# A change to a kernel

A Trainium2 kernel in raw Bass. Each change is traced through the code before it is run; then its result is given, and at the end why.

## The inputs

From the reference program:

~~~python
kernel_name = 'mk_dlrm_tower_d1_rec_r8_751ce1'
~~~

The reference program's inputs, by name, type and shape:

~~~text
dense_ctx: float32 [512, 16]
ids: int32 [512, 40]
tbl_0: float32 [12500, 32]
tbl_1: float32 [125000, 32]
tbl_2: float32 [12500, 32]
tbl_3: float32 [12500, 32]
tbl_4: float32 [1000, 32]
tbl_5: float32 [1000, 32]
tbl_6: float32 [125000, 32]
tbl_7: float32 [125000, 32]
tbl_8: float32 [1000, 32]
tbl_9: float32 [1000, 32]
tbl_10: float32 [125000, 32]
tbl_11: float32 [1250, 32]
tbl_12: float32 [1250, 32]
tbl_13: float32 [1250, 32]
tbl_14: float32 [1250, 32]
tbl_15: float32 [12500, 32]
tbl_16: float32 [12500, 32]
tbl_17: float32 [1250, 32]
tbl_18: float32 [125000, 32]
tbl_19: float32 [1250, 32]
tbl_20: float32 [12500, 32]
tbl_21: float32 [1250, 32]
tbl_22: float32 [125000, 32]
tbl_23: float32 [125000, 32]
tbl_24: float32 [1250, 32]
tbl_25: float32 [1000, 32]
tbl_26: float32 [1000, 32]
tbl_27: float32 [1250, 32]
tbl_28: float32 [1000, 32]
tbl_29: float32 [1250, 32]
tbl_30: float32 [1250, 32]
tbl_31: float32 [1250, 32]
tbl_32: float32 [1000, 32]
tbl_33: float32 [1250, 32]
tbl_34: float32 [1000, 32]
tbl_35: float32 [1000, 32]
tbl_36: float32 [1250, 32]
tbl_37: float32 [1000, 32]
tbl_38: float32 [1000, 32]
tbl_39: float32 [1250, 32]
W_top1: float32 [416, 512]
b_top1: float32 [512]
W_top2: float32 [512, 256]
b_top2: float32 [256]
W_top3: float32 [256, 1]
L0_rec_wq0: float32 [1, 40, 32]
L0_rec_wk0: float32 [1, 40, 32]
L0_rec_wv0: float32 [1, 40, 32]
L0_rec_cw0: float32 [1, 1600, 200]
L0_rec_wq1: float32 [1, 200, 32]
L0_rec_wk1: float32 [1, 40, 32]
L0_rec_wv1: float32 [1, 40, 32]
L0_rec_cw1: float32 [1, 8000, 200]
~~~

## The kernel

This version passes the check below.

~~~python
B, F, K, G1 = 512, 40, 32, 200
DENSE, H1, H2 = 16, 512, 256
P = 128
GROUPS = P // K
BLOCKS = B // P
TILES = B // GROUPS
BLOCK_TILES = P // GROUPS
HALF_TILES = 16
HALVES = TILES // HALF_TILES
HALF_ROWS = HALF_TILES * GROUPS
PAIRS0 = F * F
CHUNKS = 4
CHUNK_F = F // CHUNKS
SCALED = (3, 8, 8, 8)
PIECES = (0, 8, 16, 24, 32, 40)
NP = len(PIECES) - 1
FREED = tuple(next(i for i in range(NP) if PIECES[i + 1] >= (c + 1) * CHUNK_F) + 1 for c in range(CHUNKS))
TCHUNKS = -(-PAIRS0 // P)
TGROUP = 4
TGROUPS = -(-TCHUNKS // TGROUP)
HG = G1 // 2
WAYS = 6
FRONT_WAYS = 4
A0, A1, R0, V0 = range(FRONT_WAYS)
A, V = range(WAYS - FRONT_WAYS)
AHEAD = 2
RING = 2 * BLOCK_TILES
REGION0_F = 32
ROUND_F = 16
ROUNDS = -(-F // ROUND_F)
LOTS = (17, 23)
EARLY_SUM = slice(CHUNK_F, 3 * CHUNK_F)
WITH_GATHER = [BLOCK_TILES * i - 1 for i in range(1, BLOCKS - 1)]
def opens_half(n):
    return isinstance(n, int) and 0 < n < TILES and n % HALF_TILES == 0
def sums_half(n):
    return isinstance(n, int) and n > 1 and n % HALF_TILES == 1
def turns_rows(n):
    return opens_half(n) and n // HALF_TILES % 2 == 1 and n // (2 * HALF_TILES) + 1 < BLOCKS
def by_vector(n):
    if not isinstance(n, int):
        return (1,)
    if n == TILES - 1 or opens_half(n):
        return (0, 1, 2)
    return (0, 1) if n in WITH_GATHER else (1,)
def sum_pe(n):
    return 30 if opens_half(n) else 35
def build(nc, dram, out):
    from contextlib import ExitStack
    import concourse.bass as bass
    from concourse import mybir
    fp32 = mybir.dt.float32
    ALU = mybir.AluOpType
    ACT = mybir.ActivationFunctionType
    X = mybir.AxisListType.X
    with ExitStack() as ctx:
        def sb(name, shape, dt=fp32):
            return ctx.enter_context(nc.sbuf_tensor(name, shape, dt))
        def bank(name):
            return ctx.enter_context(nc.psum_tensor(name, [P, 512], fp32))
        def sem(name):
            return ctx.enter_context(nc.semaphore(name))
        ident = sb("ident", [P, P])
        group_sel = sb("group_sel", [P, GROUPS])
        fold = sb("fold", [P, HALF_ROWS])
        ids_sb = sb("ids_sb", [P, BLOCKS, F], mybir.dt.int32)
        field_w = sb("field_w", [P, WAYS, F])
        wq1 = sb("wq1", [P, G1])
        idle = sb("idle", [P, 1])
        cw0 = sb("cw0", [P, TCHUNKS, G1])
        cw1 = sb("cw1", [HG, 2, F, G1])
        rows = sb("rows", [P, F, K])
        emb = sb("emb", [P, RING + AHEAD, F])
        ways0 = [sb(f"ways0_{i}", [P, FRONT_WAYS, F]) for i in range(2)]
        ways1 = [sb(f"ways1_{i}", [P, WAYS - FRONT_WAYS, F]) for i in range(2)]
        ends = [sb(f"ends{i}", [P, 2, 2]) for i in range(2)]
        x0_pad = sb("x0_pad", [P, TCHUNKS * P])
        x0 = x0_pad[:, 0:PAIRS0].rearrange("p (g f) -> p g f", f=F)
        x0t = sb("x0t", [P, TCHUNKS, P])
        low0 = sb("low0", [P, F])
        sum0 = sb("sum0", [P, F])
        res = sb("res", [P, G1])
        r1 = sb("r1", [P, G1])
        low1 = sb("low1", [P, G1])
        part1 = low1
        x1 = [sb(f"x1_{i}", [P, F, G1]) for i in range(2)]
        inv1 = sb("inv1", [P, G1])
        vsel = sb("vsel", [P, 1288])
        pooled = sb("pooled", [P, 2, G1])
        pooled_t = sb("pooled_t", [HG, 2, F, GROUPS, HALF_TILES])
        z1 = sb("z1", [P, G1])
        early = z1
        zt = sb("zt", [HG, 4, B])
        b1 = sb("b1", [P, H1 // P])
        b2 = sb("b2", [P, H2 // P])
        w3 = sb("w3", [P, H2 // P])
        spare = x1[0][:, :, :].rearrange("p f g -> p (f g)")
        w1 = spare[0:HG, 0:4 * H1].rearrange("p (c n) -> p c n", c=4)
        w1d = spare[0:DENSE, 4 * H1:5 * H1]
        w2 = spare[:, 5 * H1:5 * H1 + 4 * H2].rearrange("p (c n) -> p c n", c=4)
        at = 5 * H1 + 4 * H2
        h1t = spare[:, at:at + 4 * B].rearrange("p (c n) -> p c n", c=4)
        dense_t = spare[0:DENSE, at + 6 * B:at + 7 * B]
        y_sb = spare[0:1, at + 7 * B:at + 8 * B]
        h2t = spare[:, at + 4 * B:at + 6 * B].rearrange("p (c n) -> p c n", c=2)
        turn = [bank("turn0"), bank("turn1")]
        res_bank = bank("res_bank")
        res_ps = res_bank[:, 0:G1]
        z0_ps = res_bank[0:HG, 256:256 + 2 * GROUPS].rearrange("p (c b) -> p c b", c=2)
        sum1 = [bank(f"sum1_{i}")[:, 0:G1] for i in range(2)]
        small = bank("small")
        top1 = small[:, 0:G1]
        top0 = small[:, 416:416 + F]
        rcp0 = small[:, 464:464 + F]
        pooled_ps = bank("pooled_ps")
        pooled_view = pooled_ps[:, :].rearrange("p (r g) -> p r g", r=2)
        pt_ps = pooled_ps[0:HG, :].rearrange("p (c r q) -> p c r q", c=2, r=2)
        misc = bank("misc")
        ids_in = sem("ids_in")
        loads_in = sem("loads_in")
        cw1_in = sem("cw1_in")
        mlp_in = sem("mlp_in")
        pads_cleared = sem("pads_cleared")
        ident_cleared = sem("ident_cleared")
        ident_ready = sem("ident_ready")
        sel_ready = sem("sel_ready")
        vsel_cleared = sem("vsel_cleared")
        rows_in = [sem(f"rows_in{i}") for i in range(ROUNDS)]
        emb_turned = sem("emb_turned")
        emb_ready = sem("emb_ready")
        ways0_ready = sem("ways0_ready")
        ways1_ready = sem("ways1_ready")
        scaled_ready = sem("scaled_ready")
        part1_ready = sem("part1_ready")
        total1_ready = sem("total1_ready")
        early_ready = sem("early_ready")
        outer_ready = sem("outer_ready")
        ends_ready = sem("ends_ready")
        low0_ready = sem("low0_ready")
        top0_ready = sem("top0_ready")
        shifted0 = sem("shifted0")
        exp0_ready = sem("exp0_ready")
        sum0_ready = sem("sum0_ready")
        rcp0_ready = sem("rcp0_ready")
        norm0_ready = sem("norm0_ready")
        weighed0 = sem("weighed0")
        turned0 = sem("turned0")
        x0t_ready = sem("x0t_ready")
        res_done = sem("res_done")
        res_copied = sem("res_copied")
        z0_summed = sem("z0_summed")
        z0_kept = sem("z0_kept")
        r1_ready = sem("r1_ready")
        low1_ready = sem("low1_ready")
        top1_ready = sem("top1_ready")
        terms_ready = sem("terms_ready")
        args_ready = sem("args_ready")
        exp1_ready = sem("exp1_ready")
        sum1_done = sem("sum1_done")
        inv1_ready = sem("inv1_ready")
        norm1_ready = [sem(f"norm1_ready{i}") for i in range(NP)]
        vsel_ready = sem("vsel_ready")
        pooled_done = sem("pooled_done")
        pooled_copied = sem("pooled_copied")
        pooled_turned = sem("pooled_turned")
        pooled_kept = sem("pooled_kept")
        z1_done = sem("z1_done")
        z1_copied = sem("z1_copied")
        z1_turned = sem("z1_turned")
        z1_kept = sem("z1_kept")
        h1_done = sem("h1_done")
        h1_ready = sem("h1_ready")
        h2_done = sem("h2_done")
        h2_ready = sem("h2_ready")
        y_done = sem("y_done")
        y_ready = sem("y_ready")
        stored = sem("stored")
        def need(eng, semaphore, count):
            if not isinstance(count, int) or count > 0:
                eng.wait_ge(semaphore, count)
        def tiles(eng, step, once):
            for n in range(-AHEAD, 0):
                step(n, n % 2)
            for half in range(HALVES):
                first = half * HALF_TILES
                step(first, 0)
                once(half, 0)
                step(first + 1, 1)
                once(half, 1)
                pairs = HALF_TILES // 2
                peeled = half == HALVES - 1
                with eng.Fori(1, pairs - peeled) as i:
                    step(first + 2 * i, 0)
                    step(first + 2 * i + 1, 1)
            step(TILES - 2, 0)
            step(TILES - 1, 1)
            step(TILES, 0)
            once(HALVES, 0)
            step(TILES + 1, 1)
            once(HALVES, 1)
        def stages(n):
            known = isinstance(n, int)
            return [not known or 0 <= n + ahead < TILES for ahead in (0, -1, -2, 1, 2)]
        def slot_of(m, half):
            return m % RING if isinstance(m, int) else m - half // 4 * RING
        block = ctx.enter_context(nc.Block())
        @block.sync
        def _(sp):
            sp.dma_start(ids_sb[:, :, :], dram["ids"].rearrange("(t p) f -> p t f", p=P)).then_inc(ids_in, 16)
            for g in range(GROUPS):
                at_g = slice(g * K, (g + 1) * K)
                sp.dma_start(field_w[at_g, :, :], dram["field_w"]).then_inc(loads_in, 16)
                sp.dma_start(wq1[at_g, :], dram["wq1"]).then_inc(loads_in, 16)
            full = PAIRS0 // P
            sp.dma_start(cw0[:, 0:full, :], dram["cw0"][0:full * P, :].rearrange("(c p) j -> p c j", p=P)).then_inc(loads_in, 16)
            sp.dma_start(cw0[0:PAIRS0 - full * P, full, :], dram["cw0"][full * P:PAIRS0, :]).then_inc(loads_in, 16)
            sp.dma_start(b1[:, :], dram["b1"]).then_inc(loads_in, 16)
            sp.dma_start(b2[:, :], dram["b2"]).then_inc(loads_in, 16)
            sp.dma_start(w3[:, :], dram["w3"]).then_inc(loads_in, 16)
            for c in range(2):
                sp.dma_start(cw1[:, c, :, :], dram["cw1"][:, c, :, :]).then_inc(cw1_in, 16)
            sp.wait_ge(pooled_done, NP * (TILES - 1))
            sp.dma_start(w1, dram["w1"][0:4 * HG, :].rearrange("(c p) n -> p c n", p=HG)).then_inc(mlp_in, 16)
            sp.dma_start(dense_t, dram["dense_t"]).then_inc(mlp_in, 16)
            sp.dma_start(w1d, dram["w1"][4 * HG:4 * HG + DENSE, :]).then_inc(mlp_in, 16)
            sp.dma_start(w2, dram["w2"].rearrange("(c p) n -> p c n", p=P)).then_inc(mlp_in, 16)
            sp.wait_ge(y_ready, 1)
            sp.dma_start(out, y_sb).then_inc(stored, 16)
            sp.wait_ge(stored, 16)
        LOADS = 16 * (2 * GROUPS + 2 + 3)
        @block.gpsimd
        def _(pool):
            pool.memset(ident[:, :], 0.0).then_inc(ident_cleared, 1)
            pool.wait_ge(ident_cleared, 1)
            pool.affine_select(out=ident[:, :], in_=ident[:, :], compare_op=ALU.not_equal, fill=1.0,
                               base=0, pattern=[[-1, P]], channel_multiplier=1).then_inc(ident_ready, 1)
            pool.memset(x0_pad[:, PAIRS0:], 0.0).then_inc(pads_cleared, 1)
            pool.memset(vsel[:, :], 0.0).then_inc(vsel_cleared, 1)
            pool.wait_ge(ids_in, 16)
            def gather(t, lo, hi):
                for f in range(lo, hi):
                    pool.indirect_dma_start(
                        out=rows[:, f, :], out_offset=None, in_=dram[f"tbl_{f}"],
                        in_offset=bass.IndirectOffsetOnAxis(ap=ids_sb[:, t, f:f + 1], axis=0),
                    ).then_inc(rows_in[f // ROUND_F], 16)
            gather(0, 0, F)
            pool.wait_ge(loads_in, LOADS)
            pool.wait_ge(sel_ready, 2)
            pool.wait_ge(vsel_cleared, 1)
            now = [0]
            def normalise(n, q, i):
                if i in by_vector(n):
                    return
                part = x1[q][:, PIECES[i]:PIECES[i + 1], :]
                pool.tensor_tensor(part, part, inv1[:, :].unsqueeze(1).to_broadcast([P, PIECES[i + 1] - PIECES[i], G1]),
                                   ALU.mult).then_inc(norm1_ready[i], 1)
            def gather_share(n, share):
                if not isinstance(n, int) or n >= TILES:
                    return
                half, second = n // HALF_TILES, n % HALF_TILES == 1
                if n <= 1:
                    t = 1
                    lo, hi = ((0, 8), (8, 16), (16, 24), (24, F))[n + AHEAD]
                elif half % 2 and second:
                    t = half // 2 + 2
                    lo, hi = 0, LOTS[0]
                elif half % 2 == 0 and n % HALF_TILES <= 1:
                    t = half // 2 + 1
                    lo, hi = (LOTS[1], F) if second else LOTS
                else:
                    return
                if t < BLOCKS:
                    if share == 0:
                        pool.wait_ge(emb_turned, F * t)
                    gather(t, lo + (hi - lo) * share // 4, lo + (hi - lo) * (share + 1) // 4)
            def times_e(dst, m, ways):
                at = slot_of(m, now[0])
                count = ways.stop - ways.start
                return pool.tensor_tensor(dst, emb[:, bass.ds(at, 1), :].to_broadcast([P, count, F]),
                                          field_w[:, ways, :], ALU.mult)
            def step(n, p):
                here, prev, done, back, front = stages(n)
                q = 1 - p
                if back:
                    need(pool, args_ready, CHUNKS * n)
                if front:
                    need(pool, weighed0, n + 1)
                    need(pool, ends_ready, 2 * (n + 1))
                    need(pool, top0_ready, n + 1)
                if prev:
                    need(pool, pooled_done, NP * (n - 1))
                    for lo, count, base in ((0, 8, 0), (8, 2, 8 * P)):
                        pool.tensor_tensor(
                            vsel[:, base:base + 132 * count].rearrange("p (i x) -> p i x", x=132)[:, :, 0:P]
                            .rearrange("p i (j c) -> p i j c", c=32)[:, :, :, 0:GROUPS],
                            ways1[q][:, V, 4 * lo:4 * (lo + count)].rearrange("p (i j) -> p i j", j=4)
                            .unsqueeze(3).to_broadcast([P, count, 4, GROUPS]),
                            group_sel[:, :].unsqueeze(1).unsqueeze(1).to_broadcast([P, count, 4, GROUPS]),
                            ALU.mult).then_inc(vsel_ready, 1)
                if isinstance(n, int) and (front or back):
                    newest = min(n + AHEAD, TILES - 1) // BLOCK_TILES
                    pool.wait_ge(emb_ready, ROUNDS * (newest + 1))
                if front:
                    times_e(ways0[p][:, :, :], n + 2, slice(0, FRONT_WAYS)).then_inc(ways0_ready, 1)
                if back:
                    need(pool, vsel_ready, 2 * n)
                if front:
                    pool.wait_ge(ways0_ready, n + 3)
                    need(pool, turned0, TGROUPS * (n + 2))
                    pool.tensor_tensor(x0, ways0[p][:, A0:A0 + 1, :].to_broadcast([P, F, F]),
                                       ways0[p][:, R0, :].unsqueeze(2).to_broadcast([P, F, F]),
                                       ALU.mult).then_inc(outer_ready, 1)
                elif back:
                    pool.memset(idle[:, :], 0.0)
                if back:
                    times_e(ways1[q][:, :, :], n + 1, slice(FRONT_WAYS, WAYS)).then_inc(ways1_ready, 1)
                if prev:
                    pool.wait_ge(inv1_ready, n)
                    normalise(n - 1, q, 0)
                    normalise(n - 1, q, 2)
                    normalise(n - 1, q, 3)
                gather_share(n, 0)
                gather_share(n, 1)
                if front:
                    pool.wait_ge(norm0_ready, n + 3)
                    pool.tensor_tensor(x0, x0, ways0[p][:, V0:V0 + 1, :].to_broadcast([P, F, F]),
                                       ALU.mult).then_inc(weighed0, 1)
                gather_share(n, 2)
                if prev:
                    normalise(n - 1, q, 4)
                gather_share(n, 3)
            def once(half, turn_no):
                now[0] = half
                if half % 2 and turn_no == 0 and half // 2 + 1 < BLOCKS:
                    pool.wait_ge(emb_ready, ROUNDS * (half // 2 + 2))
            tiles(pool, step, once)
        @block.vector
        def _(dve):
            dve.memset(cw0[PAIRS0 % P:P, TCHUNKS - 1, :], 0.0).then_inc(pads_cleared, 1)
            dve.wait_ge(ident_ready, 1)
            dve.tensor_reduce(group_sel[:, :], ident[:, :].rearrange("p (b k) -> p b k", k=K), X, ALU.add).then_inc(sel_ready, 1)
            dve.tensor_tensor(fold[:, :], ident[:, 0:HALF_ROWS], ident[:, HALF_ROWS:P], ALU.add).then_inc(sel_ready, 1)
            dve.wait_ge(loads_in, LOADS)
            def terms(n, p, c, lo=0, hi=CHUNK_F):
                if lo == 0:
                    need(dve, pooled_done, NP * (n - 2) + FREED[c])
                mid = CHUNK_F - SCALED[c]
                for f in range(c * CHUNK_F + lo, c * CHUNK_F + min(mid, hi)):
                    last = dve.scalar_tensor_tensor(out=x1[p][:, f, :], in0=r1[:, :], scalar=ways1[p][:, A, f:f + 1],
                                                    in1=top1, op0=ALU.mult, op1=ALU.subtract)
                if hi == CHUNK_F:
                    last.then_inc(terms_ready, 1)
            def shift(n, p, c):
                mid, hi = (c + 1) * CHUNK_F - SCALED[c], (c + 1) * CHUNK_F
                dve.wait_ge(scaled_ready, CHUNKS * n + c + 1)
                dve.tensor_tensor(x1[p][:, mid:hi, :], x1[p][:, mid:hi, :],
                                  top1.unsqueeze(1).to_broadcast([P, hi - mid, G1]), ALU.subtract).then_inc(args_ready, 1)
            def step(n, p):
                here, prev, done, back, front = stages(n)
                q = 1 - p
                if here:
                    dve.wait_ge(ways1_ready, n + 1)
                    terms(n, p, 0)
                    shift(n, p, 0)
                if prev:
                    dve.wait_ge(exp1_ready, CHUNKS * n)
                    dve.tensor_reduce(part1[:, :], x1[q][:, sum_pe(n - 1):F, :].rearrange("p f g -> p g f"), X,
                                      ALU.add).then_inc(part1_ready, 1)
                if here:
                    terms(n, p, 1)
                    shift(n, p, 1)
                if prev:
                    dve.wait_ge(sum1_done, n)
                    dve.wait_ge(part1_ready, n)
                    dve.tensor_tensor(part1[:, :], sum1[q], part1[:, :], ALU.add).then_inc(total1_ready, 1)
                if front:
                    dve.wait_ge(ways0_ready, n + 3)
                    dve.tensor_reduce(ends[p][:, 0, :], ways0[p][:, A0:A1 + 1, :], X, ALU.max).then_inc(ends_ready, 1)
                    dve.tensor_reduce(ends[p][:, 1, :], ways0[p][:, A0:A1 + 1, :], X, ALU.min).then_inc(ends_ready, 1)
                if prev:
                    dve.wait_ge(total1_ready, n)
                    for i in range(NP):
                        need(dve, norm1_ready[i], n - 1)
                    dve.reciprocal(inv1[:, :], part1[:, :]).then_inc(inv1_ready, 1)
                if front:
                    dve.wait_ge(ends_ready, 2 * (n + 3))
                    dve.tensor_scalar(low0[:, :], ways0[p][:, R0, :], ends[p][:, 1, 0:1], None, ALU.mult).then_inc(low0_ready, 1)
                if prev:
                    dve.wait_ge(inv1_ready, n)
                    for i in by_vector(n - 1):
                        piece = x1[q][:, PIECES[i]:PIECES[i + 1], :]
                        dve.tensor_tensor(piece, piece, inv1[:, :].unsqueeze(1)
                                          .to_broadcast([P, PIECES[i + 1] - PIECES[i], G1]),
                                          ALU.mult).then_inc(norm1_ready[i], 1)
                if front:
                    dve.wait_ge(low0_ready, n + 3)
                    dve.scalar_tensor_tensor(out=top0, in0=ways0[p][:, R0, :], scalar=ends[p][:, 0, 0:1], in1=low0[:, :],
                                             op0=ALU.mult, op1=ALU.max).then_inc(top0_ready, 1)
                if here:
                    terms(n, p, 2, 0, 1)
                if front:
                    dve.wait_ge(top0_ready, n + 3)
                    dve.wait_ge(outer_ready, n + 3)
                    dve.tensor_tensor(x0, x0, top0.unsqueeze(2).to_broadcast([P, F, F]),
                                      ALU.subtract).then_inc(shifted0, 1)
                if here:
                    terms(n, p, 2, 1)
                    shift(n, p, 2)
                if front:
                    dve.wait_ge(exp0_ready, n + 3)
                    dve.tensor_reduce(sum0[:, :], x0, X, ALU.add).then_inc(sum0_ready, 1)
                if here:
                    terms(n, p, 3, 0, 1)
                if front:
                    dve.wait_ge(sum0_ready, n + 3)
                    dve.reciprocal(rcp0, sum0[:, :]).then_inc(rcp0_ready, 1)
                if here:
                    terms(n, p, 3, 1)
                if front:
                    dve.wait_ge(rcp0_ready, n + 3)
                    dve.tensor_tensor(x0, x0, rcp0.unsqueeze(2).to_broadcast([P, F, F]),
                                      ALU.mult).then_inc(norm0_ready, 1)
                if back:
                    need(dve, terms_ready, CHUNKS * (n + 1))
                    need(dve, scaled_ready, CHUNKS * (n + 1))
                    dve.wait_ge(res_copied, n + 2)
                    dve.tensor_tensor(r1[:, :], res[:, :], wq1[:, :], ALU.mult).then_inc(r1_ready, 1)
                if here:
                    shift(n, p, 3)
                if back:
                    dve.wait_ge(r1_ready, n + 2)
                    dve.tensor_scalar(low1[:, :], r1[:, :], ends[q][:, 1, 1:2], None, ALU.mult).then_inc(low1_ready, 1)
                    dve.wait_ge(low1_ready, n + 2)
                    need(dve, args_ready, CHUNKS * (n + 1))
                    dve.scalar_tensor_tensor(out=top1, in0=r1[:, :], scalar=ends[q][:, 0, 1:2], in1=low1[:, :],
                                             op0=ALU.mult, op1=ALU.max).then_inc(top1_ready, 1)
                if here and sums_half(n):
                    dve.wait_ge(exp1_ready, CHUNKS * n + 3)
                    dve.tensor_reduce(early[:, :], x1[p][:, EARLY_SUM, :].rearrange("p f g -> p g f"), X,
                                      ALU.add).then_inc(early_ready, 1)
                if back:
                    dve.wait_ge(top1_ready, n + 2)
            tiles(dve, step, lambda half, turn_no: None)
        @block.scalar
        def _(act):
            act.wait_ge(loads_in, LOADS)
            def keep_rows(t, r):
                lo, hi = r * ROUND_F, min(F, (r + 1) * ROUND_F)
                act.wait_ge(emb_turned, F * t + hi)
                src = misc[:, 0:(hi - lo) * BLOCK_TILES].rearrange("p (f t) -> p t f", t=BLOCK_TILES)
                base = t % 2 * BLOCK_TILES
                if t == 2:
                    act.copy(emb[:, RING:RING + AHEAD, lo:hi], src[:, 0:AHEAD, :])
                act.copy(emb[:, base:base + BLOCK_TILES, lo:hi], src).then_inc(emb_ready, 1)
            for r in range(ROUNDS):
                keep_rows(0, r)
            now = [0]
            def scale(n, p, c):
                if c == 0:
                    act.wait_ge(r1_ready, n + 1)
                    act.wait_ge(ways1_ready, n + 1)
                need(act, pooled_done, NP * (n - 2) + FREED[c])
                for f in range((c + 1) * CHUNK_F - SCALED[c], (c + 1) * CHUNK_F):
                    last = act.activation(x1[p][:, f, :], r1[:, :], ACT.Copy, scale=ways1[p][:, A, f:f + 1])
                last.then_inc(scaled_ready, 1)
            def exp1(n, p, c):
                act.wait_ge(args_ready, CHUNKS * n + c + 1)
                part = x1[p][:, c * CHUNK_F:(c + 1) * CHUNK_F, :]
                act.activation(part, part, ACT.Exp).then_inc(exp1_ready, 1)
            def keep_turned0(n, g):
                if g == 0:
                    need(act, res_done, n)
                act.wait_ge(turned0, TGROUPS * n + g + 1)
                lo, hi = TGROUP * g, min(TGROUP * (g + 1), TCHUNKS)
                act.copy(x0t[:, lo:hi, :], turn[g % 2][:, 0:(hi - lo) * P].rearrange("p (c q) -> p c q", q=P)
                         ).then_inc(x0t_ready, 1)
            def step(n, p):
                here, prev, done, back, front = stages(n)
                if here:
                    scale(n, p, 1)
                if back:
                    keep_turned0(n + 1, 0)
                    keep_turned0(n + 1, 1)
                if here:
                    exp1(n, p, 0)
                if back:
                    keep_turned0(n + 1, 2)
                    keep_turned0(n + 1, 3)
                if done:
                    act.wait_ge(pooled_done, NP * (n - 1))
                    need(act, pooled_turned, n - 2)
                    act.copy(pooled[:, :, :], pooled_view[:, :, 0:G1]).then_inc(pooled_copied, 1)
                if here:
                    scale(n, p, 2)
                if here:
                    exp1(n, p, 1)
                if front:
                    act.wait_ge(shifted0, n + 3)
                    act.activation(x0, x0, ACT.Exp).then_inc(exp0_ready, 1)
                if done:
                    act.wait_ge(pooled_turned, n - 1)
                    if isinstance(n, int):
                        t = (n - 2) % HALF_TILES
                        spot = lambda v: v[:, :, :, t]
                        need(act, z1_done, (n - 2) // HALF_TILES)
                    else:
                        spot = lambda v: v[:, :, :, bass.ds(n - 2 - now[0] * HALF_TILES, 1)].rearrange("p c q o -> p c (q o)")
                        need(act, z1_done, now[0])
                    flat = pooled_t[:, :, :, :, :].rearrange("p c f b t -> p c (f b) t")
                    act.copy(spot(flat[:, :, 0:REGION0_F * GROUPS, :]), pt_ps[:, :, 0, :]).then_inc(pooled_kept, 1)
                    v = spot(flat[:, :, REGION0_F * GROUPS:F * GROUPS, :]).rearrange("p c (j x) -> p c j x", j=4)
                    act.copy(v, pt_ps[:, :, 1, :].rearrange("p c (j x) -> p c j x", j=4)[:, :, :, 0:8]).then_inc(pooled_kept, 1)
                if turns_rows(n):
                    keep_rows(n // (2 * HALF_TILES) + 1, 0)
                if here:
                    scale(n, p, 3)
                if back:
                    act.wait_ge(res_done, n + 2)
                    need(act, z0_summed, n + 1)
                    need(act, r1_ready, n + 1)
                    act.copy(res[:, :], res_ps).then_inc(res_copied, 1)
                if here:
                    exp1(n, p, 2)
                if turns_rows(n):
                    keep_rows(n // (2 * HALF_TILES) + 1, 1)
                if here:
                    exp1(n, p, 3)
                if back:
                    act.wait_ge(z0_summed, n + 2)
                    act.copy(zt[:, 0:2, bass.ds(GROUPS * (n + 1), GROUPS)], z0_ps).then_inc(z0_kept, 1)
                if turns_rows(n):
                    keep_rows(n // (2 * HALF_TILES) + 1, 2)
                if back:
                    scale(n + 1, 1 - p, 0)
            def once(half, turn_no):
                now[0] = half
                if half and turn_no:
                    act.wait_ge(z1_done, half)
                    need(act, z1_turned, half - 1)
                    act.copy(z1[:, :], misc[:, 0:G1]).then_inc(z1_copied, 1)
                    act.wait_ge(z1_turned, half)
                    dst = zt[:, 2:4, (half - 1) * HALF_ROWS:half * HALF_ROWS].rearrange("p c (t b) -> p c b t", b=GROUPS)
                    for c in range(2):
                        act.copy(dst[:, c], misc[0:HG, 256 + HALF_ROWS * c:256 + HALF_ROWS * (c + 1)]
                                 .rearrange("p (b t) -> p b t", t=HALF_TILES)).then_inc(z1_kept, 1)
            tiles(act, step, once)
            for m in range(H1 // P):
                act.wait_ge(h1_done, m + 1)
                act.activation(h1t[:, m, :], turn[m % 2][:, :], ACT.Relu, bias=b1[:, m:m + 1]).then_inc(h1_ready, 1)
            for m in range(H2 // P):
                act.wait_ge(h2_done, m + 1)
                act.activation(h2t[:, m, :], turn[m % 2][:, :], ACT.Relu, bias=b2[:, m:m + 1]).then_inc(h2_ready, 1)
            act.wait_ge(y_done, 1)
            act.copy(y_sb.rearrange("o (x g t) -> o x t g", g=GROUPS, t=BLOCK_TILES),
                     res_bank[0:1, :].rearrange("o (x t g) -> o x t g", g=GROUPS, t=BLOCK_TILES)).then_inc(y_ready, 1)
        @block.tensor
        def _(pe):
            pe.wait_ge(ident_ready, 1)
            pe.wait_ge(pads_cleared, 2)
            pe.wait_ge(sel_ready, 2)
            pe.wait_ge(loads_in, LOADS)
            def turn_rows(t, r):
                lo, hi = r * ROUND_F, min(F, (r + 1) * ROUND_F)
                pe.wait_ge(rows_in[r], 16 * (hi - lo) * (t + 1))
                need(pe, emb_ready, ROUNDS * t + r)
                if r == 0:
                    need(pe, z1_kept, 2 * (2 * t - 2))
                for f in range(lo, hi):
                    at_f = slice((f - lo) * BLOCK_TILES, (f - lo + 1) * BLOCK_TILES)
                    for g in range(GROUPS):
                        at_g = slice(g * K, (g + 1) * K)
                        last = pe.matmul(misc[at_g, at_f], rows[:, f, :],
                                         ident[:, at_g], start=True, stop=True)
                    last.then_inc(emb_turned, 1)
            for r in range(ROUNDS):
                turn_rows(0, r)
            def sums(n, p, c):
                if sums_half(n) and c in (1, 2):
                    if c == 2:
                        pe.wait_ge(early_ready, n // HALF_TILES)
                        pe.matmul(sum1[p], ident[:, :], early[:, :], start=False, stop=False)
                    return
                pe.wait_ge(exp1_ready, CHUNKS * n + c + 1)
                if c == 0:
                    need(pe, total1_ready, n - 1)
                count = sum_pe(n)
                hi = min(count, (c + 1) * CHUNK_F)
                for f in range(c * CHUNK_F, hi):
                    last = pe.matmul(sum1[p], ident[:, :], x1[p][:, f, :], start=f == 0, stop=f == count - 1)
                if c * CHUNK_F < hi == count:
                    last.then_inc(sum1_done, 1)
            def turn0(n, g):
                if g == 0:
                    pe.wait_ge(weighed0, n + 1)
                need(pe, x0t_ready, TGROUPS * n + g - 1)
                for c in range(TGROUP * g, min(TGROUP * (g + 1), TCHUNKS)):
                    last = pe.transpose(turn[g % 2][:, (c % TGROUP) * P:(c % TGROUP + 1) * P],
                                        x0_pad[:, c * P:(c + 1) * P], ident[:, :])
                last.then_inc(turned0, 1)
            def pool_k(n, q, i):
                if i == 0:
                    pe.wait_ge(vsel_ready, 2 * (n + 1))
                    need(pe, pooled_kept, 2 * n)
                pe.wait_ge(norm1_ready[i], n + 1)
                for f in range(PIECES[i], PIECES[i + 1]):
                    j, region = f % 4, f // REGION0_F
                    row, count = (f - REGION0_F * region) // 4, (REGION0_F, F - REGION0_F)[region] // 4
                    last = pe.matmul(pooled_ps[32 * j:32 * (j + 1), 256 * region:256 * region + G1],
                                     vsel[:, 32 * f:32 * (f + 1)], x1[q][:, f, :],
                                     start=row == 0, stop=row == count - 1)
                last.then_inc(pooled_done, 1)
            Z1_SLOTS = -(-2 * F // 3)
            SLOTS_IN = [(c, slot) for c in range(2) for slot in range(F)]
            def z1_part(half, part):
                lo, hi = part * Z1_SLOTS, min(2 * F, (part + 1) * Z1_SLOTS)
                if lo == 0:
                    pe.wait_ge(cw1_in, 32)
                    pe.wait_ge(pooled_kept, 2 * HALF_TILES * half)
                    need(pe, z1_kept, 2 * (half - 1))
                    pe.wait_ge(emb_ready, ROUNDS * min(BLOCKS, 1 + (half + 1) // 2))
                flat = pooled_t[:, :, :, :, :].rearrange("p c f b t -> p c f (b t)")
                for c, slot in SLOTS_IN[lo:hi]:
                    if slot < REGION0_F:
                        f = slot // 8 + 4 * (slot % 8)
                    else:
                        f = REGION0_F + (slot - REGION0_F) // 2 + 4 * (slot % 2)
                    side = slot % 2
                    last = pe.matmul(misc[HALF_ROWS * side:HALF_ROWS * (side + 1), 0:G1], flat[:, c, slot, :],
                                     cw1[:, c, f, :], start=c == 0 and slot < 2, stop=c == 1 and slot >= F - 2)
                if hi == 2 * F:
                    last.then_inc(z1_done, 1)
            def step(n, p):
                here, prev, done, back, front = stages(n)
                q = 1 - p
                if prev:
                    sums(n - 1, q, 3)
                if back:
                    turn0(n + 1, 0)
                    turn0(n + 1, 1)
                if done:
                    pool_k(n - 2, p, 4)
                if back:
                    turn0(n + 1, 2)
                    turn0(n + 1, 3)
                if back:
                    need(pe, z0_kept, n + 1)
                    for c in range(TCHUNKS):
                        if c % TGROUP == 0:
                            pe.wait_ge(x0t_ready, TGROUPS * (n + 1) + c // TGROUP + 1)
                        last = pe.matmul(res_ps, x0t[:, c, :], cw0[:, c, :], start=c == 0, stop=c == TCHUNKS - 1)
                    last.then_inc(res_done, 1)
                if here:
                    sums(n, p, 0)
                if done:
                    pe.wait_ge(pooled_copied, n - 1)
                    for c in range(2):
                        for r in range(2):
                            last = pe.transpose(pt_ps[:, c, r, :], pooled[:, r, c * HG:(c + 1) * HG], ident[:, :])
                    last.then_inc(pooled_turned, 1)
                if sums_half(n):
                    z1_part(n // HALF_TILES, 0)
                if turns_rows(n):
                    turn_rows(n // (2 * HALF_TILES) + 1, 0)
                if here:
                    sums(n, p, 1)
                if prev:
                    pool_k(n - 1, q, 0)
                    pool_k(n - 1, q, 1)
                    pool_k(n - 1, q, 2)
                if sums_half(n):
                    z1_part(n // HALF_TILES, 1)
                if turns_rows(n):
                    turn_rows(n // (2 * HALF_TILES) + 1, 1)
                if back:
                    pe.wait_ge(res_copied, n + 2)
                    for c in range(2):
                        last = pe.matmul(z0_ps[:, c, :], res[:, c * HG:(c + 1) * HG], group_sel[:, :], start=True, stop=True)
                    last.then_inc(z0_summed, 1)
                if here:
                    sums(n, p, 2)
                if prev:
                    pool_k(n - 1, q, 3)
                if sums_half(n):
                    z1_part(n // HALF_TILES, 2)
                if turns_rows(n):
                    turn_rows(n // (2 * HALF_TILES) + 1, 2)
            def z1_fold(half):
                pe.wait_ge(z1_copied, half)
                for c in range(2):
                    last = pe.matmul(misc[0:HG, 256 + HALF_ROWS * c:256 + HALF_ROWS * (c + 1)],
                                     z1[:, c * HG:(c + 1) * HG], fold[:, :], start=True, stop=True)
                last.then_inc(z1_turned, 1)
            def once(half, turn_no):
                if half and turn_no:
                    z1_fold(half)
            tiles(pe, step, once)
            pe.wait_ge(mlp_in, 64)
            pe.wait_ge(z1_kept, 2 * HALVES)
            pe.wait_ge(z0_kept, TILES)
            for m in range(H1 // P):
                need(pe, h1_ready, m - 1)
                cols = slice(m * P, (m + 1) * P)
                for c in range(4):
                    pe.matmul(turn[m % 2][:, :], w1[:, c, cols], zt[:, c, :], start=c == 0, stop=False)
                pe.matmul(turn[m % 2][:, :], w1d[:, cols], dense_t, start=False, stop=True).then_inc(h1_done, 1)
            pe.wait_ge(h1_ready, H1 // P)
            for m in range(H2 // P):
                for c in range(H1 // P):
                    last = pe.matmul(turn[m % 2][:, :], w2[:, c, m * P:(m + 1) * P], h1t[:, c, :],
                                     start=c == 0, stop=c == H1 // P - 1)
                last.then_inc(h2_done, 1)
            pe.wait_ge(h2_ready, H2 // P)
            for c in range(H2 // P):
                last = pe.matmul(res_bank[0:1, :], w3[:, c:c + 1], h2t[:, c, :], start=c == 0, stop=c == H2 // P - 1)
            last.then_inc(y_done, 1)
def kernel(**inputs):
    import numpy as np
    import concourse.bacc as bacc
    from concourse import mybir
    from concourse.bass_utils import run_bass_kernel_spmd
    a = {k: np.asarray(v) for k, v in inputs.items()}
    by_k = lambda name: a[name][0].T
    laid = {
        "ids": a["ids"],
        "field_w": np.stack([by_k(f"L0_rec_{w}") for w in ("wk0", "wk1", "wq0", "wv0", "wk1", "wv1")], axis=1),
        "wq1": by_k("L0_rec_wq1"),
        "cw0": a["L0_rec_cw0"][0].reshape(F, F, G1).transpose(1, 0, 2).reshape(PAIRS0, G1),
        "cw1": a["L0_rec_cw1"][0].reshape(F, 2, HG, G1).transpose(2, 1, 0, 3),
        "dense_t": a["dense_ctx"].reshape(BLOCKS, GROUPS, BLOCK_TILES, DENSE).transpose(3, 0, 2, 1).reshape(DENSE, B),
        "w1": a["W_top1"],
        "b1": a["b_top1"].reshape(H1 // P, P).T,
        "w2": a["W_top2"],
        "b2": a["b_top2"].reshape(H2 // P, P).T,
        "w3": a["W_top3"].reshape(H2 // P, P).T,
    }
    for f in range(F):
        laid[f"tbl_{f}"] = a[f"tbl_{f}"]
    laid = {k: np.ascontiguousarray(v) for k, v in laid.items()}
    nc = bacc.Bacc("TRN2", target_bir_lowering=False, num_devices=1)
    dram = {k: nc.dram_tensor(f"in_{k}", v.shape, mybir.dt.from_np(v.dtype), kind="ExternalInput").ap() for k, v in laid.items()}
    out = nc.dram_tensor("out", (B, 1), mybir.dt.float32, kind="ExternalOutput").ap()
    build(nc, dram, out.rearrange("b o -> o b"))
    r = run_bass_kernel_spmd(nc, [{f"in_{k}": v for k, v in laid.items()}], core_ids=[0])
    return r.results[0]["out"]
~~~

## The check

Each version is built for the chip and then run in the instruction-level simulator with its race detector on. The run must end, and the outputs must be finite and agree with the reference within bounds. A version can fail by a data race, a semaphore race, a deadlock, NaN or inf, wrong values, a read of memory that it has not written, or a refusal by the build. The simulator fills memory that was never written with NaN and refuses most reads of bytes that still belong to an earlier tile.

## Change 1, to the kernel above

~~~diff
--- before.py
+++ after.py
@@ -355,6 +355,10 @@
                 dve.wait_ge(scaled_ready, CHUNKS * n + c + 1)
                 dve.tensor_tensor(x1[p][:, mid:hi, :], x1[p][:, mid:hi, :],
                                   top1.unsqueeze(1).to_broadcast([P, hi - mid, G1]), ALU.subtract).then_inc(args_ready, 1)
+            def normalise(n, q, i):
+                part = x1[q][:, PIECES[i]:PIECES[i + 1], :]
+                dve.tensor_tensor(part, part, inv1[:, :].unsqueeze(1).to_broadcast([P, PIECES[i + 1] - PIECES[i], G1]),
+                                  ALU.mult).then_inc(norm1_ready[i], 1)
             def step(n, p):
                 here, prev, done, back, front = stages(n)
                 q = 1 - p
@@ -387,11 +391,7 @@
                     dve.tensor_scalar(low0[:, :], ways0[p][:, R0, :], ends[p][:, 1, 0:1], None, ALU.mult).then_inc(low0_ready, 1)
                 if prev:
                     dve.wait_ge(inv1_ready, n)
-                    for i in by_vector(n - 1):
-                        piece = x1[q][:, PIECES[i]:PIECES[i + 1], :]
-                        dve.tensor_tensor(piece, piece, inv1[:, :].unsqueeze(1)
-                                          .to_broadcast([P, PIECES[i + 1] - PIECES[i], G1]),
-                                          ALU.mult).then_inc(norm1_ready[i], 1)
+                    normalise(n - 1, q, by_vector(n - 1)[0])
                 if front:
                     dve.wait_ge(low0_ready, n + 3)
                     dve.scalar_tensor_tensor(out=top0, in0=ways0[p][:, R0, :], scalar=ends[p][:, 0, 0:1], in1=low0[:, :],
@@ -406,6 +406,9 @@
                 if here:
                     terms(n, p, 2, 1)
                     shift(n, p, 2)
+                if prev:
+                    for i in by_vector(n - 1)[1:]:
+                        normalise(n - 1, q, i)
                 if front:
                     dve.wait_ge(exp0_ready, n + 3)
                     dve.tensor_reduce(sum0[:, :], x0, X, ALU.add).then_inc(sum0_ready, 1)
@@ -494,7 +497,7 @@
                     scale(n, p, 2)
                 if here:
                     exp1(n, p, 1)
-                if front:
+                if front and not sums_half(n):
                     act.wait_ge(shifted0, n + 3)
                     act.activation(x0, x0, ACT.Exp).then_inc(exp0_ready, 1)
                 if done:
@@ -512,6 +515,9 @@
                     act.copy(v, pt_ps[:, :, 1, :].rearrange("p c (j x) -> p c j x", j=4)[:, :, :, 0:8]).then_inc(pooled_kept, 1)
                 if turns_rows(n):
                     keep_rows(n // (2 * HALF_TILES) + 1, 0)
+                if front and sums_half(n):
+                    act.wait_ge(shifted0, n + 3)
+                    act.activation(x0, x0, ACT.Exp).then_inc(exp0_ready, 1)
                 if here:
                     scale(n, p, 3)
                 if back:
@@ -667,8 +673,6 @@
                     pool_k(n - 1, q, 0)
                     pool_k(n - 1, q, 1)
                     pool_k(n - 1, q, 2)
-                if sums_half(n):
-                    z1_part(n // HALF_TILES, 1)
                 if turns_rows(n):
                     turn_rows(n // (2 * HALF_TILES) + 1, 1)
                 if back:
@@ -676,12 +680,13 @@
                     for c in range(2):
                         last = pe.matmul(z0_ps[:, c, :], res[:, c * HG:(c + 1) * HG], group_sel[:, :], start=True, stop=True)
                     last.then_inc(z0_summed, 1)
+                if sums_half(n):
+                    z1_part(n // HALF_TILES, 1)
+                    z1_part(n // HALF_TILES, 2)
                 if here:
                     sums(n, p, 2)
                 if prev:
                     pool_k(n - 1, q, 3)
-                if sums_half(n):
-                    z1_part(n // HALF_TILES, 2)
                 if turns_rows(n):
                     turn_rows(n // (2 * HALF_TILES) + 1, 2)
             def z1_fold(half):
~~~

### Trace

1. The hunks, in the diff's order.
   - Vector hunk 1: adds helper `normalise(n, q, i)`, touching `x1[q]`, `inv1`, `norm1_ready[i]`.
   - Vector hunk 2: after `inv1_ready` only `by_vector(n - 1)[0]` is normalised.
   - Vector hunk 3: the pieces `by_vector(n - 1)[1:]` move behind `shift(n, p, 2)`, before the `exp0_ready` wait.
   - Scalar hunks 4 and 5: where `sums_half(n)`, the Exp over `x0` moves behind the `pooled_kept` copies and before `scale(n, p, 3)`.
   - Tensor hunks 6 and 7: `z1_part(.., 1)` and `z1_part(.., 2)` move behind the `z0_summed` matmuls and ahead of `sums(n, p, 2)`. They touch bank `misc` and `z1_done`.

2. Which steps change on Vector? `by_vector` gives `(1,)` for a loop register and for ordinary integers, so `[1:]` is empty. It gives `(0, 1, 2)` for 16, 32, ..., 112 and 127, and `(0, 1)` for 31 and 63. The moved work is therefore in steps 17, 33, ..., 113, in step 128, and in steps 32 and 64. The engines still split the pieces alike, since Pool returns on `if i in by_vector(n)`. The operands are the same views as before. At n=128 `here` is false, so nothing lies between the pieces except skipped blocks.

3. Can the late pieces meet a new `inv1`? At step 17 the moved ops read `inv1` for tile 16. The next writer is the step 18 reciprocal, behind `need(dve, norm1_ready[i], n - 1)` = 17 for every piece. Counts start at tile 0, so 17 includes tile 16. Pool's next increment of `norm1_ready[0]` is behind `pool.wait_ge(inv1_ready, n)`, which that reciprocal feeds. The increments of the two engines stay ordered.

4. Can `x1[q]` be overwritten before the late pieces run? `scale(n + 1, 1 - p, 0)` waits for `pooled_done` at NP*(n-1)+2. At n=17 that is 82, which includes `pool_k(16, .., 1)`, itself behind `norm1_ready[1]` at 17. Piece 2 (fields 16 to 23) is next written by chunk 1 (needing piece 2 pooled, FREED[1]=3) and chunk 2 (FREED[2]=4). `pe.wait_ge(norm1_ready[i], n + 1)` closes it.

5. Does putting pieces 1 and 2 behind `shift(17, p, 2)` make a cycle? The shift waits for `scaled_ready` 71. Scalar's `scale(17, p, 2)` needs `pooled_done` 75+4=79, reached by `pool_k(15, .., 3)` in Tensor's step 16. Scalar's earlier wait `NP * (n - 1)` = 80 is met by `pool_k(15, .., 4)`, early in Tensor's step 17. The shifted `x0` on Vector waits for `outer_ready` 20. Pool needs `turned0` 4*19=76, made by `turn0(18, 3)`, also ahead of `pool_k(16, .., 1)`. No edge returns to the late pieces.

6. Does the late Exp make a cycle? At n=17 Scalar first waits for `pooled_turned` 16 and `z1_done` (15//16)=0. Tensor reaches that transpose after `sums(17, p, 0)`, which needs `exp1_ready` 69 and `total1_ready` 16; neither needs the Exp. Vector then gets `exp0_ready` 20 after its own moved pieces. The `x0` order remains `shifted0`, Exp, `exp0_ready`. `keep_rows` cannot fall in the same step, since `turns_rows` wants n%16==0. This closes.

7. Does the Tensor move block itself? `z1_part(1, 0)` stays where it was and waits for `pooled_kept` 32, which Scalar gives at step 17 before the moved Exp. Parts 1 and 2 now follow `pe.wait_ge(res_copied, n + 2)` = 19. Scalar's `res` copy comes after the Exp, whose `shifted0` 20 does not need Tensor past `turn0`. The accumulation in `misc` is still a contiguous set of its own group; `sums` writes `sum1[p]`, another bank. No deadlock.

8. What did the old place of part 2 order? `last.then_inc(z1_done, 1)` is on the last matmul of part 2. Previously `sums(n, p, 2)` was issued before that matmul. In a `sums_half` step that call does:
   `pe.wait_ge(early_ready, n // HALF_TILES)` and `pe.matmul(sum1[p], ident[:, :], early[:, :], ...)`.
   The buffer is an alias: `early = z1`. The Trainium skill's tensor engine page says matmuls start and complete in program order, so `z1_done` used to prove that `early` had been written and read. Now `z1_done` comes before the wait for `early_ready`.

9. Who writes `z1` after `z1_done`? Scalar, in `once(1, 1)` after step 17: `act.wait_ge(z1_done, half)`, `need(act, z1_turned, half - 1)` (0, skipped), then `act.copy(z1[:, :], misc[:, 0:G1])`. That is all [P, 200] of the same bytes Vector fills with `dve.tensor_reduce(early[:, :], ...)`.

10. Does some other Scalar wait in step 17 order the copy after Vector's `early`?
   - `exp1(17, p, 3)` waits for `args_ready` 72, from `shift(n, p, 3)`, before the reduce.
   - `scale(18, .., 0)` waits for `r1_ready` 19, issued before the reduce, for `ways1_ready` 19 from Pool, and for `pooled_done` 82 from `pool_k(16, .., 1)`, ahead of `sums(17, p, 2)`.
   - `z0_summed` 19 is ahead of `sums(17, p, 2)` as well.
   - Pool's `ways1` op for tile 18 is gated by `args_ready` 68 and `vsel_ready`, not by `early_ready`.
   No Scalar wait names `early_ready` or `sum1_done` 18. `total1_ready` does not gate this copy either.

11. Consequence at step 17: once `z1_done` reaches 1 and Scalar finishes its step, the copy into `z1` is unordered with Vector's write of `early` and with Tensor's read of it. Both are real cross-engine pairs on SBUF. A late `early` write could also corrupt what `z1_fold` reads, except that Tensor waits for `early_ready` 1 before `z1_fold(1)`; the copy itself still has no such guard. If the copy lands between the reduce and the matmul, the softmax sum of tile 17 is wrong as well. The pattern repeats at 33, ..., 113. At 129 `here` is false and no `early` exists.

12. Other effects of a later part 1: the `pooled_t` overwrite at step 18 still waits for `z1_done` 1 through `now[0]`, and `once(1, 1)` has already waited. This closes.

13. Weighing: the Vector and Scalar moves hold, no wait closes a ring, and no semaphore count changes. The missing order on the bytes shared by `early` and `z1` exists on every schedule, first at step 17. Wrong sums are only a possible later effect. The forecast is that the race detector reports the Scalar copy to `z1` against the `early` accesses.

Verdict before the run: it fails with a data race (chance of passing: 4 in 100).

### Result

The version failed with a data race.

~~~text
RaceCondition: Single-core race (core 0)
WRITE(z1) without proper synchronization with prior op READ(z1) which is PE instruction #2261, but this WRITE is only synchronized with PE instructions through #2260.
Prior Instruction I-8876 :  PE Matmult wait:S[early_ready]>=1 out=[dt.float32@sum1_1_set:[[512, 128], [1, 200]]] in=[dt.float32@z1_set:[[200, 128], [1, 200]], dt.float32@ident_set:[[128, 128], [1, 128]]] start_tensor_calc=False stop_tensor_calc=False tile_size=(128, 128) tile_position=(0, 0) 
Current Instruction I-5050 : ACT TensorCopy wait:S[z1_done]>=1 out=[dt.float32@z1_set:[[200, 128], [1, 200]]] in=[dt.float32@misc_set:[[512, 128], [1, 200]]]  update:S[z1_copied]++1
~~~

## Trying a fix

Steps 8 to 11 found this. PE #2261, waiting for `early_ready` >= 1, reads `z1`. Scalar's copy, waiting for `z1_done` >= 1, is ordered only through #2260. Scalar needs a signal from that matmul or a later one; one on the matmul itself keeps both `z1_part` calls where the change put them.

~~~diff
--- before.py
+++ after.py
@@ -135,4 +135,5 @@
         total1_ready = sem("total1_ready")
         early_ready = sem("early_ready")
+        early_summed = sem("early_summed")
         outer_ready = sem("outer_ready")
         ends_ready = sem("ends_ready")
@@ -544,4 +545,5 @@
                     act.wait_ge(z1_done, half)
                     need(act, z1_turned, half - 1)
+                    act.wait_ge(early_summed, min(half, HALVES - 1))
                     act.copy(z1[:, :], misc[:, 0:G1]).then_inc(z1_copied, 1)
                     act.wait_ge(z1_turned, half)
@@ -585,5 +587,5 @@
                     if c == 2:
                         pe.wait_ge(early_ready, n // HALF_TILES)
-                        pe.matmul(sum1[p], ident[:, :], early[:, :], start=False, stop=False)
+                        pe.matmul(sum1[p], ident[:, :], early[:, :], start=False, stop=False).then_inc(early_summed, 1)
                     return
                 pe.wait_ge(exp1_ready, CHUNKS * n + c + 1)
~~~

The copy now follows the matmul that reads `early`, and through `early_ready` also Vector's write. Only tiles 17 to 113 have an early sum, seven in all, so the cap at `HALVES - 1` keeps the last copy from waiting for an eighth. At step 17 the matmul needs `exp1_ready` 71, which Scalar gives before the new wait, so no ring forms. What remains is a second fault in the moved work that the race hid, which seems unlikely. Chance of passing: 91 in 100.

The patched version passed the check.

The run confirms that the added signal orders the copy, and that the cap at seven lets the last half finish; the patched version was not run on a chip. It cures the fault and keeps every hunk of the change. What it gives up is one Scalar wait per half on Tensor's read of `early`. A buffer of its own for `early` would also end the sharing, but SBUF room for it was not checked.

## Why change 1 failed

A semaphore proves only the work that completes up to its own increment. The Trainium skill's tensor engine page says that matmuls start and complete in program order, so an increment also covers the matmuls issued before it, but none issued after it. Before the change that order alone let one count guard the shared bytes.

A chip gives no more order than this. A copy that lands between Vector's reduce and the matmul puts wrong data into the sum of tile 17. A copy that lands before the reduce is overwritten before `z1_fold` reads it. How often either would happen was not measured.

The trace in hindsight. Steps 8 to 10 decided it: the alias, the increment that now precedes the read, and the search for another Scalar wait.

Step 11 is false in "except that Tensor waits for `early_ready` 1 before `z1_fold(1)`". That wait does not protect the copied values: if Scalar copies first, Vector's reduce overwrites them, and the wait makes the fold read after that overwrite. In the patched version the copy itself comes after the reduce, which closes this case too.

The recounted values 71, 79, 82, 76, 69, 32 and 19 agree with the code. The passing run supports steps 2 to 7 and step 12 for the moves taken together, since the patched version leaves all of them in place, both `z1_part` calls included. No step rested on left-out lines.

To carry over. When work carrying a semaphore increment moves ahead of other work on its engine, check which reads and writes that increment used to cover, and follow aliases such as `early = z1` to every access on another engine that relied on it.
